# A change to a kernel

A Trainium2 kernel in Tile for eight cores. Each change is traced through the code before it is run; then its result is given, and at the end why.

## The inputs

From the reference program:

~~~python
kernel_name = 'mk_flamingo_gated_d2_seqx_r8_54fc59'
~~~

The reference program's inputs, by name, type and shape, before any split over the cores:

~~~text
x: bfloat16 [8, 128, 256]
fside_S2_0: bfloat16 [128]
ctx_2048: bfloat16 [8, 128, 256]
mask_Bx1x2048_fk1: bfloat16 [8, 1, 256]
g_xattn: bfloat16 [2]
g_ffn: bfloat16 [2]
L0_xattn_k: bfloat16 [16, 256]
L0_ffn_kernel: bfloat16 [256, 256]
L0_ffn_bias: bfloat16 [256]
L1_xattn_Wq: bfloat16 [128, 128]
L1_xattn_bq: bfloat16 [128]
L1_xattn_Wk: bfloat16 [128, 128]
L1_xattn_bk: bfloat16 [128]
L1_xattn_Wv: bfloat16 [128, 128]
L1_xattn_bv: bfloat16 [128]
L1_ffn_gate_w: bfloat16 [8, 256]
L1_ffn_w_gate: bfloat16 [8, 256, 176]
L1_ffn_w_up: bfloat16 [8, 256, 176]
L1_ffn_w_down: bfloat16 [8, 176, 256]
L1_ffn_sw_gate: bfloat16 [256, 704]
L1_ffn_sw_up: bfloat16 [256, 704]
L1_ffn_sw_down: bfloat16 [704, 256]
L1_ffn_shared_gate_w: bfloat16 [256, 1]
~~~

## The kernel

This version passes the check below.

~~~python
import numpy as np
import ml_dtypes
import concourse.bass as bass
from concourse import mybir
BF = mybir.dt.bfloat16
F16 = mybir.dt.float16
F32 = mybir.dt.float32
ALU = mybir.AluOpType
ACT = mybir.ActivationFunctionType
AX = mybir.AxisListType
P = 128
D = 256
NH0, HD0 = 16, 8
NH1 = 16
NE, FI, FS = 8, 176, 704
MAGIC = 12582912.0
EPS = 1e-5
def input_shard_spec():
    b = ("core_a", "core_b", "hbm")
    return {
        "x": (b, None, None),
        "ctx_2048": (b, None, None),
        "mask_Bx1x2048_fk1": (b, None, None),
    }
def _const_table():
    c = {}
    p = np.arange(P)
    c["exp"] = (p[:, None] % 32 == np.arange(256)[None, :] // 8).astype(float)
    c["tri"] = (p[:, None] + p[None, :] >= 127).astype(float)
    c["ex2"] = (p[:, None] % 16 == np.arange(P)[None, :] // 8).astype(float)
    c["m16"] = (p[:, None] // 16 == np.arange(8)[None, :]).astype(float)
    z = np.zeros((P, 240))
    for hh in range(2):
        for i in range(8):
            for j in range(8):
                z[hh * 64 + i * 8 + j, 112 + hh * 8 + j] = 1.0
    c["sel"] = z
    c["blk"] = (p[:, None] // 8 == p[None, :] // 8).astype(float)
    c["hm"] = ((p[:, None] // 8) % 4 == np.arange(4)[None, :]).astype(float)
    c["ones"] = np.ones((P, P))
    c["zero"] = np.zeros((P, P))
    off, o, cols = {}, 0, []
    for k, v in c.items():
        off[k] = (o, v.shape[1])
        o += v.shape[1]
        cols.append(v)
    return np.concatenate(cols, 1).astype(ml_dtypes.bfloat16), off
def kernel(tc, ins, outs):
    nc = tc.nc
    table, off = _const_table()
    cdram = nc.inline_tensor(table)
    with tc.sbuf_pool(name="work", bufs=1) as wp:
        def st(shape, dt, name, **kw):
            return wp.tile(shape, dt, name=name, **kw)
        every = st([P, 8, D], BF, "every")
        mine = st([P, D], BF, "mine")
        with tc.manual_schedule():
            _body(tc, nc, ins, st, off, cdram, mine)
        ov = outs[0][:, :, :].rearrange("r p f -> p r f")
        halves = [slice(0, 64), slice(64, P)]
        with tc.collective(replica_groups=[list(range(8))], shared_outs=[every[:]], sems=2) as cc:
            for n, hf in enumerate(halves):
                cc.remote_dma_broadcast_einops(every[hf], mine[hf], remote_sem=cc.sems[n], repeat="R p f -> S p R f")
            for n, hf in enumerate(halves):
                cc.wait_inc(cc.sems[n], 16, acquire=[every[hf]])
        for hf in halves:
            nc.sync.dma_start(out=ov[hf], in_=every[hf])
def _body(tc, nc, ins, st, off, cdram, mine):
    V_, S_, G_, T_, SY = nc.vector, nc.scalar, nc.gpsimd, nc.tensor, nc.sync
    x_sb = st([P, D], BF, "x_sb")
    c_sb = st([P, D], BF, "c_sb")
    NC1 = off["sel"][0]
    cst = st([P, NC1], BF, "cst")
    cs2 = st([P, off["zero"][0] - NC1], BF, "cs2")
    T_sb = st([P, NH0, D], BF, "T_sb")
    skip = st([P, 1], BF, "skip")
    gts = st([P, 4], BF, "gts")
    kd = ins["L0_xattn_k"][:, :]
    kscr = nc.dram_tensor("kscr", [8, 384], BF)
    kern = st([P, 2, D], BF, "kern")
    b0 = st([P, D], BF, "b0")
    b0c = st([P, 2], BF, "b0c")
    wqkv = st([P, 3, P], BF, "wqkv")
    bqk = st([P, 2], BF, "bqk")
    bv = st([1, P], BF, "bv")
    ms16 = st([P, 2], BF, "ms16")
    mrow = st([1, D], BF, "mrow")
    gw = st([9, D], BF, "gw")
    wg = st([P, NE, 2, FI], BF, "wg")
    wu = st([P, NE, 2, FI], BF, "wu")
    sg = st([P, 2, FS], BF, "sg")
    su = st([P, 2, FS], BF, "su")
    wd = st([P, 11, D], BF, "wd")
    sd = st([P, 6, D], BF, "sd")
    gx, gf, bb, mk = ins["g_xattn"][:], ins["g_ffn"][:], ins["L0_ffn_bias"][:], ins["mask_Bx1x2048_fk1"][0, 0, :]
    def C(k):
        o, n = off[k]
        return cst[:, o : o + n] if o < NC1 else cs2[:, o - NC1 : o - NC1 + n]
    def load_T(h, src, base, step):
        SY.dma_start(out=T_sb[:, h : h + 4, :], in_=bass.AP(tensor=src.tensor, offset=base, ap=[[1, P], [step, 4], [1, D]]))
    SY.dma_start(out=x_sb[:], in_=ins["x"][0, :, :])
    S_.dma_start(out=c_sb[:], in_=ins["ctx_2048"][0, :, :])
    ks = kscr[:, :]
    load_T(4, kd, 4 * D - 127, D)
    SY.dma_start(out=cst[:], in_=cdram[:, 0:NC1])
    load_T(8, kd, 8 * D - 127, D)
    SY.dma_start(
        out=bass.AP(tensor=ks.tensor, offset=P, ap=[[4 * 384, 2], [384, 4], [1, D]]),
        in_=bass.AP(tensor=kd.tensor, offset=0, ap=[[12 * D, 2], [D, 4], [1, D]]))
    SY.dma_start(out=kscr[:, 0:P], in_=cdram[0:8, off["zero"][0] : off["zero"][0] + P])
    SY.dma_start(out=kern[:], in_=ins["L0_ffn_kernel"][:, :].rearrange("(c p) f -> p c f", p=P))
    SY.dma_start(out=cs2[:], in_=cdram[:, NC1 : off["zero"][0]])
    load_T(12, ks, 4 * 384 + 1, 384)
    load_T(0, ks, 1, 384)
    SY.dma_start(out=b0[:], in_=bass.AP(tensor=bb.tensor, offset=0, ap=[[0, P], [1, D]]))
    SY.dma_start(out=b0c[:], in_=bass.AP(tensor=bb.tensor, offset=0, ap=[[1, P], [P, 2]]))
    for n, k in enumerate(["L1_xattn_Wq", "L1_xattn_Wk", "L1_xattn_Wv"]):
        SY.dma_start(out=wqkv[:, n, :], in_=ins[k][:, :])
    SY.dma_start(out=bqk[:, 0:1], in_=ins["L1_xattn_bq"][:].rearrange("(p o) -> p o", o=1))
    SY.dma_start(out=bqk[:, 1:2], in_=ins["L1_xattn_bk"][:].rearrange("(p o) -> p o", o=1))
    SY.dma_start(out=ms16[:], in_=bass.AP(tensor=mk.tensor, offset=mk.offset, ap=[[1, P], [P, 2]]))
    SY.dma_start(out=bv[:], in_=ins["L1_xattn_bv"][:].rearrange("(o p) -> o p", o=1))
    SY.dma_start(out=gw[0:8, :], in_=ins["L1_ffn_gate_w"][:, :])
    SY.dma_start(out=gw[8:9, :], in_=ins["L1_ffn_shared_gate_w"][:, :].rearrange("d o -> o d"))
    SY.dma_start(out=mrow[:], in_=ins["mask_Bx1x2048_fk1"][0, :, :])
    SY.dma_start(out=sg[:], in_=ins["L1_ffn_sw_gate"][:, :].rearrange("(p c) i -> p c i", c=2))
    SY.dma_start(out=su[:], in_=ins["L1_ffn_sw_up"][:, :].rearrange("(p c) i -> p c i", c=2))
    for w, k in ((wg, "L1_ffn_w_gate"), (wu, "L1_ffn_w_up")):
        SY.dma_start(out=w[:].rearrange("p e c i -> p e (c i)"), in_=ins[k][:, :, :].rearrange("e (p c) i -> p e (c i)", c=2))
    SY.dma_start(out=sd[:, 0:5, :], in_=ins["L1_ffn_sw_down"][0 : 5 * P, :].rearrange("(c p) h -> p c h", p=P))
    SY.dma_start(out=sd[0:64, 5, :], in_=ins["L1_ffn_sw_down"][5 * P : FS, :])
    SY.dma_start(
        out=wd[:], in_=ins["L1_ffn_w_down"][:, :, :].rearrange("e i h -> (e i) h").rearrange("(c p) h -> p c h", p=P)
    )
    nhalf = st([P, 1], F32, "nhalf")
    V_.memset(nhalf[:], -0.5)
    warm = st([P, 1], F32, "warm")
    S_.preload_act_table_set("natural_log_exp_and_others")
    eps = st([P, 1], F32, "eps")
    V_.memset(eps[:], EPS)
    ident = st([P, P], BF, "ident")
    identf = st([P, P], F32, "identf")
    zz = st([P, 2 * D], BF, "zz")
    V_.memset(zz[:], 0.0)
    G_.memset(ident[:], 1.0)
    G_.affine_select(
        out=ident[:], in_=ident[:], pattern=[[-1, P]], compare_op=ALU.is_equal, fill=0.0, base=0, channel_multiplier=1)
    G_.dma_start(out=skip[:], in_=ins["fside_S2_0"][:].rearrange("(p o) -> p o", o=1))
    G_.dma_start(out=gts[:, 0:2], in_=bass.AP(tensor=gx.tensor, offset=0, ap=[[0, P], [1, 2]]))
    G_.dma_start(out=gts[:, 2:4], in_=bass.AP(tensor=gf.tensor, offset=0, ap=[[0, P], [1, 2]]))
    V_.tensor_copy(out=identf[:], in_=ident[:])
    ident = ident[:]
    dcol = st([1, 8, 10], BF, "dcol")
    V_.memset(dcol[:], 0.0)
    V_.memset(dcol[:, :, 8:9], 1.0)
    magic = st([P, 2], F32, "magic")
    V_.memset(magic[:, 0:1], MAGIC)
    V_.memset(magic[:, 1:2], -MAGIC)
    def chunks(ap):
        return ap.rearrange("p (c m) -> p c m", c=2)
    def pow_rstd(var, rs, scale, nm):
        ve = st([P, 1], F32, "ve" + nm)
        G_.tensor_scalar(out=ve[:], in0=var, scalar1=scale, scalar2=EPS, op0=ALU.mult, op1=ALU.add)
        G_.tensor_tensor(out=rs[:], in0=ve[:], in1=nhalf[:], op=ALU.pow)
    def act_rstd(ss, rs):
        S_.activation(out=rs[:], in_=ss[:], func=ACT.Ln, scale=1.0 / D, bias=eps[:])
        S_.activation(out=rs[:], in_=rs[:], func=ACT.Exp, scale=-0.5)
    with (
        tc.psum_pool(name="ps_t", bufs=1) as ps_t,
        tc.psum_pool(name="ps_y", bufs=2) as ps_y,
        tc.psum_pool(name="ps_w", bufs=2) as ps_w,
    ):
        spare = ps_t.tile([P, 2 * D], F32, name="spare", tag="d")
        def busy(n):
            for _ in range(n):
                T_.matmul(spare[:], zz[:, 0:P], zz[:], start=True, stop=True)
        busy(6)
        s6 = st([P, 6], F32, "s6")
        mv = st([P, 2], F32, "mv")
        V_.bn_stats(out=s6[:], in_=x_sb[:])
        V_.bn_aggr(out=mv[:], in_=s6[:])
        v = st([P, 2, P], F32, "v")
        V_.tensor_scalar(out=v[:], in0=chunks(x_sb[:])[:, :, ::-1], scalar1=mv[:, 0:1], scalar2=None, op0=ALU.subtract)
        r0 = st([P, 1], F32, "r0")
        sr = st([P, 1], F32, "sr")
        pow_rstd(mv[:, 1:2], r0, 1.0, "0")
        G_.tensor_tensor(out=sr[:], in0=skip[:], in1=r0[:], op=ALU.mult)
        gt = st([P, 4], F32, "gt")
        cT_ps = ps_t.tile([P, 2, P], BF, name="cT_ps", tag="a")
        cT = st([P, 2, P], BF, "cT")
        cr = st([P, 2, P], BF, "cr")
        S_.copy(out=cr[:], in_=chunks(c_sb[:])[:, :, ::-1])
        for c in range(2):
            T_.transpose(cT_ps[:, c, :], cr[:, c, :], ident)
        S_.copy(out=cT[:], in_=cT_ps[:])
        vT_ps = ps_t.tile([P, 2, P], F32, name="vT_ps", tag="b")
        for c in range(2):
            T_.transpose(vT_ps[:, c, :], v[:, c, :], identf[:])
        busy(1)
        vT2 = spare[:, 0:64].rearrange("p (c d) -> p c d", c=2)
        for c in range(2):
            T_.transpose(vT2[:, c, :], v[0:32, c, :], identf[0:32, 0:32])
        vTs = st([P, 2, 32], F32, "vTs")
        ex2 = st([P, P], F32, "ex2")
        rm = st([P, 8], F32, "rm")
        rx = st([P, 8], F32, "rx")
        S_.copy(out=ex2[:], in_=C("ex2"))
        S_.copy(out=vTs[:], in_=vT2)
        x1r = st([P, 8, D], F32, "x1r")
        xps = {}
        def expand(t2):
            xps[t2] = xp = ps_w.tile([P, 2, D], F32, name="xp", tag="w")
            for n in range(2):
                eo = off["exp"][0] + n * P
                T_.matmul(xp[:, n, :], cst[16 * t2 : 16 * t2 + 32, eo : eo + P], c_sb[16 * t2 : 16 * t2 + 32, :], start=True, stop=True)
        def evac(t2):
            for n in range(2):
                S_.activation(out=x1r[:, t2 + n, :], in_=xps[t2][:, n, :], func=ACT.Copy, scale=rx[:, t2 + n : t2 + n + 1])
        expand(2)
        kv = st([P, 2, NH0, 8, 8], F16, "kv")
        def mkkv(eng, vT, h0, o):
            for c in range(2):
                eng.tensor_tensor(
                    out=kv[:, c, h0 : h0 + 4, :, :],
                    in0=vT[:, c, o : o + 32].rearrange("p (h i) -> p h i", i=8).unsqueeze(3).to_broadcast([P, 4, 8, 8]),
                    in1=cT[:, c, h0 * 8 : h0 * 8 + 32].rearrange("p (h j) -> p h j", j=8).unsqueeze(2).to_broadcast([P, 4, 8, 8]),
                    op=ALU.mult)
        mkkv(V_, vT_ps, 4, 32)
        V_.tensor_scalar(out=rm[:], in0=C("m16"), scalar1=r0[:], scalar2=None, op0=ALU.mult)
        rx_ps = ps_t.tile([P, 8], F32, name="rx_ps", tag="a")
        T_.matmul(rx_ps[:], ex2[:], rm[:], start=True, stop=True)
        S_.copy(out=rx[:], in_=rx_ps[:])
        evac(2)
        Tt = st([P, 8, P], BF, "Tt")
        tri = C("tri").unsqueeze(1).to_broadcast([P, 4, P])
        V_.tensor_tensor(out=Tt[:, 0:4, :], in0=T_sb[:, 4:8, 0:P], in1=tri, op=ALU.mult)
        G_.tensor_tensor(out=Tt[:, 4:8, :], in0=T_sb[:, 8:12, 0:P], in1=tri, op=ALU.mult)
        mkkv(V_, vT_ps, 8, 64)
        mkkv(V_, vT_ps, 12, 96)
        mkkv(G_, vTs, 0, 0)
        yx = st([P, 8, D], F16, "yx")
        def conv(t, y_ps, n):
            for hh in range(2):
                h = 2 * t + hh
                o = y_ps[hh * 64 : hh * 64 + 64, n, :]
                l0 = kv[:, 0, h, :, :].rearrange("p i j -> p (i j)")
                l1 = kv[:, 1, h, :, :].rearrange("p i j -> p (i j)")
                if 4 <= h < 12:
                    tr = Tt[:, h - 4, :]
                    T_.matmul(o[:, 0:P], l0, tr, start=True, stop=False, skip_group_check=True)
                    T_.matmul(o[:, P:D], l0, T_sb[:, h, P:D], start=False, stop=False, skip_group_check=True)
                else:
                    tr = T_sb[:, h, 0:P]
                    T_.matmul(o, l0, T_sb[:, h, :], start=True, stop=False, skip_group_check=True)
                T_.matmul(o[:, P:D], l1, tr, start=False, stop=True, skip_group_check=True)
        def gate(t, y_ps, n):
            V_.tensor_tensor(out=yx[:, t, :], in0=y_ps[:, n, :], in1=x1r[:, t, :], op=ALU.mult)
        acc = ps_t.tile([P, D], F32, name="acc", tag="c")
        def gather(t, first=False, last=False):
            so = off["sel"][0] - NC1
            T_.matmul(acc[:], cs2[:, so + 112 - 16 * t : so + 240 - 16 * t], yx[:, t, :], start=first, stop=last)
        def y_tile():
            return ps_y.tile([P, 2, D], F32, name="y_ps")
        expand(4)
        ya = y_tile()
        conv(2, ya, 0)
        conv(3, ya, 1)
        S_.activation(out=gt[:], in_=gts[:], func=ACT.Exp, scale=2.0)
        evac(4)
        gate(2, ya, 0)
        gate(3, ya, 1)
        vc = st([P, 2, P], F32, "vc")
        vx = st([P, 2, P], F16, "vx")
        G_.tensor_tensor(out=vc[:], in0=v[:][:, :, ::-1], in1=chunks(c_sb[:]), op=ALU.mult)
        G_.tensor_scalar(out=vx[:], in0=vc[:], scalar1=sr[:], scalar2=None, op0=ALU.mult)
        kT = ps_w.tile([P, 2, D], BF, name="kT", tag="w")
        for f in range(2):
            for c in range(2):
                T_.transpose(kT[:, f, c * P : (c + 1) * P], kern[:, c, f * P : (f + 1) * P], ident)
        kTs = st([P, 2, D], BF, "kTs")
        S_.copy(out=kTs[:], in_=kT[:])
        yb = y_tile()
        conv(4, yb, 0)
        conv(5, yb, 1)
        expand(6)
        evac(6)
        gather(2, first=True)
        gather(3)
        gate(4, yb, 0)
        gate(5, yb, 1)
        expand(0)
        evac(0)
        ya = y_tile()
        conv(6, ya, 0)
        conv(7, ya, 1)
        am = st([P, 4], F32, "am")
        ami = st([P, 4], F32, "ami")
        V_.tensor_reduce(out=am[:, 0:2], in_=kTs[:], axis=AX.X, op=ALU.max, apply_absolute_value=True)
        S_ps = ps_t.tile([P, D], F32, name="S_ps", tag="b")
        T_.matmul(S_ps[:], C("blk"), vx[:].rearrange("p c m -> p (c m)"), start=True, stop=True)
        gather(4)
        gather(5)
        yb = y_tile()
        conv(0, yb, 0)
        conv(1, yb, 1)
        gate(6, ya, 0)
        V_.tensor_scalar(out=am[:, 0:2], in0=am[:, 0:2], scalar1=1.0 / 127.0, scalar2=1e-35, op0=ALU.mult, op1=ALU.max)
        gate(7, ya, 1)
        V_.reciprocal(out=ami[:, 0:2], in_=am[:, 0:2])
        G_.tensor_scalar(out=gt[:], in0=gt[:], scalar1=1.0, scalar2=None, op0=ALU.add)
        V_.reciprocal(out=gt[:], in_=gt[:])
        G_.tensor_scalar(out=gt[:], in0=gt[:], scalar1=-2.0, scalar2=1.0, op0=ALU.mult, op1=ALU.add)
        z = st([P, D], F16, "z")
        V_.tensor_tensor(out=z[:], in0=S_ps[:], in1=c_sb[:], op=ALU.mult)
        gather(6)
        gather(7)
        T_.matmul(acc[:], ident, z[:], start=False, stop=False)
        gate(0, yb, 0)
        gate(1, yb, 1)
        V_.tensor_reduce(out=am[:, 2:3], in_=b0[:], axis=AX.X, op=ALU.max, apply_absolute_value=True)
        gather(0)
        gather(1, last=True)
        x1 = st([P, D], F32, "x1")
        sm1 = st([P, 1], F32, "sm1")
        nm1 = st([P, 1], F32, "nm1")
        V_.scalar_tensor_tensor(out=x1[:], in0=acc[:], scalar=gt[:, 0:1], in1=x_sb[:], op0=ALU.mult, op1=ALU.add, accum_out=sm1[:])
        V_.tensor_scalar(out=nm1[:], in0=sm1[:], scalar1=-1.0 / D, scalar2=None, op0=ALU.mult)
        V_.tensor_scalar(out=am[:, 2:3], in0=am[:, 2:3], scalar1=1.0 / 127.0, scalar2=1e-35, op0=ALU.mult, op1=ALU.max)
        qt = st([P, 2, D], F32, "qt")
        kq = st([P, 2, D], F16, "kq")
        for f in range(2):
            S_.activation(out=qt[:, f, :], in_=kTs[:, f, :], func=ACT.Identity, scale=ami[:, f : f + 1], bias=magic[:, 0:1])
            G_.tensor_scalar(out=qt[:, f, :], in0=qt[:, f, :], scalar1=MAGIC + 127.0, scalar2=MAGIC - 127.0, op0=ALU.min, op1=ALU.max)
            G_.tensor_scalar(out=kq[:, f, :], in0=qt[:, f, :], scalar1=-MAGIC, scalar2=am[:, f : f + 1], op0=ALU.add, op1=ALU.mult)
        wT_ps = ps_w.tile([P, 3, P], BF, name="wT_ps", tag="w")
        for n in range(3):
            T_.transpose(wT_ps[:, n, :], wqkv[:, n, :], ident)
        busy(2)
        wT = st([P, 3, P], BF, "wT")
        S_.copy(out=wT[:], in_=wT_ps[:])
        k_ps = ps_w.tile([P, D], F32, name="k_ps", tag="w")
        T_.matmul(k_ps[:], wT[:, 1, :], c_sb[:], start=True, stop=True)
        busy(4)
        rs1 = st([P, 1], F32, "rs1")
        vs1 = st([P, 1], F32, "vs1")
        sq = st([P, D], F32, "sq")
        S_.activation(out=sq[:], in_=x1[:], func=ACT.Square, bias=nm1[:], accum_out=vs1[:])
        act_rstd(vs1, rs1)
        xc = st([P, D + 1], F32, "xc")
        G_.memset(xc[:, D : D + 1], 127e-35)
        V_.tensor_scalar(out=xc[:, 0:D], in0=x1[:], scalar1=nm1[:], scalar2=None, op0=ALU.add)
        a0 = st([P, 4], F32, "a0")
        V_.reciprocal(out=ami[:, 2:3], in_=am[:, 2:3])
        V_.tensor_reduce(out=a0[:, 0:1], in_=xc[:], axis=AX.X, op=ALU.max, apply_absolute_value=True)
        V_.reciprocal(out=a0[:, 1:2], in_=a0[:, 0:1])
        qb = st([P, 2], F32, "qb")
        qbi = st([P, 2], F16, "qbi")
        b0f = st([P, D], F32, "b0f")
        G_.tensor_scalar(out=qb[:], in0=b0c[:], scalar1=ami[:, 2:3], scalar2=MAGIC, op0=ALU.mult, op1=ALU.add)
        G_.tensor_scalar(out=qb[:], in0=qb[:], scalar1=MAGIC + 127.0, scalar2=MAGIC - 127.0, op0=ALU.min, op1=ALU.max)
        G_.tensor_scalar(out=qbi[:], in0=qb[:], scalar1=-MAGIC, scalar2=None, op0=ALU.add)
        G_.tensor_scalar(out=a0[:, 2:3], in0=a0[:, 0:1], scalar1=rs1[:], scalar2=1.0 / 127.0, op0=ALU.mult, op1=ALU.mult)
        kqp = ps_t.tile([P, 2, D], F32, name="kqp", tag="a")
        for f in range(2):
            for c in range(2):
                T_.matmul(kqp[:, c, f * P : (f + 1) * P], kq[:, f, c * P : (c + 1) * P], ident, start=True, stop=True)
        kqd = st([P, 2, D], F16, "kqd")
        S_.copy(out=kqd[:], in_=kqp[:])
        q0 = st([P, D], F32, "q0")
        V_.tensor_scalar(out=q0[:], in0=xc[:, 0:D], scalar1=a0[:, 1:2], scalar2=1.0, op0=ALU.mult, op1=ALU.min)
        V_.tensor_scalar(out=q0[:], in0=q0[:], scalar1=127.0, scalar2=MAGIC, op0=ALU.mult, op1=ALU.add)
        qT_ps = ps_t.tile([P, 2, P], F32, name="qT_ps", tag="b")
        qT = st([P, 2, P], BF, "qT")
        for c in range(2):
            T_.transpose(qT_ps[:, c, :], q0[:, c * P : (c + 1) * P], identf[:])
        b0_ps = ps_w.tile([P, D], F32, name="b0_ps", tag="w")
        for c in range(2):
            T_.matmul(b0_ps[:, c * P : (c + 1) * P], qbi[:, c : c + 1].to_broadcast([P, P]), ident, start=True, stop=True)
        S_.activation(out=b0f[:], in_=b0_ps[:], func=ACT.Copy, scale=am[:, 2:3])
        V_.tensor_scalar(out=qT[:], in0=qT_ps[:], scalar1=-MAGIC, scalar2=-127.0, op0=ALU.add, op1=ALU.max)
        y2 = ps_t.tile([P, D], F32, name="y2", tag="c")
        for c in range(2):
            T_.matmul(y2[:], qT[:, c, :], kqd[:, c, :], start=(c == 0), stop=(c == 1))
        y = st([P, D], F32, "y")
        yr = st([P, D], F32, "yr")
        V_.scalar_tensor_tensor(out=y[:], in0=y2[:], scalar=a0[:, 2:3], in1=b0f[:], op0=ALU.mult, op1=ALU.add)
        V_.tensor_scalar(out=yr[:], in0=y[:], scalar1=0.0, scalar2=None, op0=ALU.max, op1=ALU.max, accum_out=a0[:, 3:4])
        e0 = st([P, 3], F32, "e0")
        V_.tensor_scalar(out=e0[:, 0:1], in0=a0[:, 3:4], scalar1=1.0 / 127.0, scalar2=1e-35, op0=ALU.mult, op1=ALU.max)
        V_.reciprocal(out=e0[:, 1:2], in_=e0[:, 0:1])
        bqkf = st([P, 2], F32, "bqkf")
        hmf = st([P, 2, 4], F32, "hmf")
        ms = st([P, 2], F32, "ms")
        tmr = st([1, D], BF, "tmr")
        negm = st([1, D], BF, "negm")
        V = st([P, 2, NH1, 10], F16, "V")
        G_.tensor_copy(out=ms[:], in_=ms16[:])
        G_.tensor_copy(out=bqkf[:], in_=bqk[:])
        G_.tensor_copy(out=hmf[:, 0, :], in_=C("hm"))
        G_.tensor_scalar(out=hmf[:, 1, :], in0=hmf[:, 0, :], scalar1=bqkf[:, 1:2], scalar2=None, op0=ALU.mult)
        G_.tensor_tensor(out=e0[:, 2:3], in0=e0[:, 0:1], in1=gt[:, 2:3], op=ALU.mult)
        V_.tensor_scalar(out=yr[:], in0=yr[:], scalar1=e0[:, 1:2], scalar2=127.0, op0=ALU.mult, op1=ALU.min)
        V_.tensor_scalar(out=yr[:], in0=yr[:], scalar1=MAGIC, scalar2=-MAGIC, op0=ALU.add, op1=ALU.add)
        x2 = st([P, D], F32, "x2")
        sm2 = st([P, 1], F32, "sm2")
        nm2 = st([P, 1], F32, "nm2")
        V_.scalar_tensor_tensor(out=x2[:], in0=yr[:], scalar=e0[:, 2:3], in1=x1[:], op0=ALU.mult, op1=ALU.add, accum_out=sm2[:])
        V_.tensor_scalar(out=nm2[:], in0=sm2[:], scalar1=-1.0 / D, scalar2=None, op0=ALU.mult)
        ones = C("ones")
        v_ps = ps_w.tile([P, 2, P], F32, name="v_ps", tag="w")
        for c in range(2):
            T_.matmul(v_ps[:, c, :], c_sb[:, c * P : (c + 1) * P], wT[:, 2, :], start=True, stop=False)
            T_.matmul(v_ps[:, c, :], ones[0:1, :], bv[:], start=False, stop=True)
        km = st([P, 4, D], F16, "km")
        for j in range(4):
            S_.activation(out=km[:, j, :], in_=k_ps[:], func=ACT.Identity, scale=hmf[:, 0, j : j + 1], bias=hmf[:, 1, j : j + 1])
        for c in range(2):
            S_.activation(
                out=V[:, c, :, 0:8], in_=v_ps[:, c, :].rearrange("p (h d) -> p h d", d=8), func=ACT.Copy, scale=ms[:, c : c + 1])
            G_.tensor_copy(out=V[:, c, :, 8:9], in_=ms[:, c : c + 1].unsqueeze(2).to_broadcast([P, NH1, 1]))
        gT_ps = ps_w.tile([P, 2, 10], BF, name="gT_ps", tag="w")
        for c in range(2):
            T_.transpose(gT_ps[:, c, 0:9], gw[:, c::2], ident[0:9, 0:9])
        busy(7)
        n2 = st([P, D], F16, "n2")
        vs2 = st([P, 1], F32, "vs2")
        rs2 = st([P, 1], F32, "rs2")
        wqr = st([P, P], F16, "wqr")
        S_.activation(out=sq[:], in_=x2[:], func=ACT.Square, bias=nm2[:], accum_out=vs2[:])
        gwT = st([P, 2, 9], BF, "gwT")
        V_.tensor_scalar(out=n2[:], in0=x2[:], scalar1=nm2[:], scalar2=None, op0=ALU.add)
        act_rstd(vs2, rs2)
        S_.copy(out=gwT[:], in_=gT_ps[:, :, 0:9])
        G_.tensor_scalar(out=tmr[:], in0=mrow[:], scalar1=-1e38, scalar2=1e38, op0=ALU.mult, op1=ALU.add)
        G_.tensor_scalar(out=tmr[:], in0=tmr[:], scalar1=1.0, scalar2=1e-30, op0=ALU.mult, op1=ALU.add)
        G_.tensor_scalar(out=negm[:], in0=mrow[:], scalar1=-1.0, scalar2=1e6 * np.sqrt(8.0), op0=ALU.add, op1=ALU.mult)
        V_.tensor_scalar(out=wqr[:], in0=wT[:, 0, :], scalar1=rs2[:], scalar2=None, op0=ALU.mult)
        q_ps = [ps_t.tile([P, P], F32, name="q_ps" + g, tag=g) for g in "bc"]
        q = st([P, D], F16, "q")
        for t in range(2):
            T_.matmul(q_ps[t][:], wqr[:], n2[:, t * P : (t + 1) * P], start=True, stop=True)
        V_.tensor_scalar(out=q[:, 0:P], in0=q_ps[0][:], scalar1=bqkf[:, 0:1], scalar2=None, op0=ALU.add)
        S_.activation(out=q[:, P:D], in_=q_ps[1][:], func=ACT.Identity, bias=bqkf[:, 0:1])
        busy(2)
    isq = 1.0 / np.sqrt(8.0)
    with (
        tc.psum_pool(name="ps_s", bufs=3, reuse_waits="tile") as ps_s,
        tc.psum_pool(name="ps_o", bufs=1, reuse_waits="tile") as ps_o,
        tc.sbuf_pool(name="pp", bufs=3) as pp,
    ):
        o_ps = [ps_o.tile([P, 2 * D], F32, name=f"o_ps{g}") for g in range(2)]
        ov = [o[:, 0:160].rearrange("p (t h e) -> p t h e", t=2, h=8) for o in o_ps]
        on = st([P, 2, NH1, 8], F16, "on")
        den = st([P, 2, NH1], F32, "den")
        NG = 8
        sps, pes = {}, {}
        def init():
            for g in range(2):
                for t in range(2):
                    T_.matmul(
                        ov[g][:, t, :, :], tmr[:, t * P : (t + 1) * P], dcol[:], start=True, stop=False, skip_group_check=True)
        def scores(k):
            j, gg = k // 2, k % 2
            s_ps = sps[k] = ps_s.tile([P, 2, 2, D], F32, name="s_ps")
            for c in range(2):
                for g2 in range(2):
                    r = 32 * (2 * gg + g2)
                    T_.matmul(s_ps[:, g2, c, :], km[r : r + 32, j, c * P : (c + 1) * P], q[r : r + 32, :], start=True, stop=True)
        def expo(k):
            pe = pes[k] = pp.tile([P, 2, 2, D], BF, name="pe")
            S_.activation(out=pe[:], in_=sps[k][:], func=ACT.Exp, scale=isq)
        def pv(k):
            j, gg = k // 2, k % 2
            for g2 in range(2):
                h = 4 * (2 * gg + g2) + j
                for t in range(2):
                    for c in range(2):
                        T_.matmul(
                            ov[gg][:, t, 4 * g2 + j, 0:9], pes[k][:, g2, c, t * P : (t + 1) * P], V[:, c, h, 0:9],
                            start=False, stop=(c == 1), skip_group_check=True)
        def norm(g, sl):
            n = len(range(*sl.indices(8)))
            hd = slice(8 * g + sl.start, 8 * g + sl.stop, sl.step)
            V_.reciprocal(out=den[:, :, hd], in_=ov[g][:, :, sl, 8:9].rearrange("p t h o -> p t (h o)"))
            V_.tensor_tensor(
                out=on[:, :, hd, :], in0=ov[g][:, :, sl, 0:8], in1=den[:, :, hd].unsqueeze(3).to_broadcast([P, 2, n, 8]), op=ALU.mult)
        def hs(k):
            return k % 2, slice(k // 2, k // 2 + 5, 4)
        qa = st([P, 2], F32, "qa")
        qk = st([P, 1], BF, "qk")
        bd = st([1, 1], F32, "bd")
        flag = st([1, 1], mybir.dt.int32, "flag")
        V_.tensor_reduce(out=qa[:, 0:1], in_=q[:], axis=AX.X, op=ALU.max, apply_absolute_value=True)
        V_.tensor_reduce(out=qa[:, 1:2], in_=km[:].rearrange("p j s -> p (j s)"), axis=AX.X, op=ALU.max, apply_absolute_value=True)
        V_.tensor_tensor(out=qk[:], in0=qa[:, 0:1], in1=qa[:, 1:2], op=ALU.mult)
        cen = st([P, 3 * P], F16, "cen")
        V_.memset(cen[:], -1.0 / D)
        V_.tensor_tensor(out=cen[:, P : 2 * P], in0=cen[:, P : 2 * P], in1=ident, op=ALU.add)
        x2c = st([P, D], F32, "x2c")
        V_.tensor_scalar(out=x2c[:], in0=x2[:], scalar1=nm2[:], scalar2=None, op0=ALU.add)
        for k in range(3):
            scores(k)
        init()
        for _ in range(8):
            T_.matmul(o_ps[0][:, D : 2 * D], zz[:, 0:P], zz[:, 0:D], start=True, stop=True, skip_group_check=True)
        T_.matmul(o_ps[1][0:1, D : D + P], qk[:], C("blk"), start=True, stop=True, skip_group_check=True)
        V_.tensor_reduce(out=bd[:], in_=o_ps[1][0:1, D : D + P], axis=AX.X, op=ALU.max)
        V_.tensor_scalar(out=flag[:], in0=bd[:], scalar1=60.0 / isq, scalar2=None, op0=ALU.is_le)
        E = mybir.EngineType
        for k in range(NG):
            expo(k)
            if k == 4:
                ok = nc.values_load(flag[0:1, 0:1], engines=[E.PE, E.DVE, E.Activation, E.Pool, E.SP], min_val=0, max_val=1)
            pv(k)
            if k + 3 < NG:
                scores(k + 3)
            for _ in range(2 if k < 6 else 0):
                T_.matmul(o_ps[k % 2][:, D : 2 * D], zz[:, 0:P], zz[:, 0:D], start=True, stop=True, skip_group_check=True)
            if k < NG - 1:
                norm(*hs(k))
        with tc.If(ok < 1, preferred_fallthrough_block=False):
            init()
            qm = st([P, 4, D], F16, "qm")
            V_.memset(qm[:], 0.0)
            for a in range(4):
                V_.tensor_copy(out=qm[32 * a : 32 * a + 32, a, :], in_=q[32 * a : 32 * a + 32, :])
            with tc.For_i(0, 4) as j:
                for a in range(4):
                    s_ps = ps_s.tile([P, 2, 2, D], F32, name="s_ps")
                    mx = st([P, 2], F32, "mx", bufs=2)
                    pr = st([P, 2, D], BF, "pr", bufs=2)
                    pT = st([P, 2, D], BF, "pT", bufs=2)
                    for t in range(2):
                        T_.matmul(s_ps[:, 0, t, :], qm[:, a, t * P : (t + 1) * P], km[:, bass.ds(j, 1), :], start=True, stop=False)
                        T_.matmul(s_ps[:, 0, t, :], ones[0:1, :], negm[:], start=False, stop=True)
                    V_.tensor_reduce(out=mx[:], in_=s_ps[:, 0, :, :], axis=AX.X, op=ALU.max)
                    V_.tensor_scalar(out=mx[:], in0=mx[:], scalar1=-isq, scalar2=None, op0=ALU.mult)
                    for t in range(2):
                        S_.activation(out=pr[:, t, :], in_=s_ps[:, 0, t, :], func=ACT.Exp, scale=isq, bias=mx[:, t : t + 1])
                    for t in range(2):
                        for c in range(2):
                            T_.matmul(s_ps[:, 1, t, c * P : (c + 1) * P], pr[:, t, c * P : (c + 1) * P], ident, start=True, stop=True)
                    V_.tensor_copy(out=pT[:], in_=s_ps[:, 1, :, :])
                    for t in range(2):
                        for c in range(2):
                            T_.matmul(
                                ov[a // 2][:, t, bass.ds(j + 4 * (a % 2), 1), 0:9], pT[:, t, c * P : (c + 1) * P], V[:, c, bass.ds(j + 4 * a, 1), 0:9],
                                start=False, stop=(c == 1), skip_group_check=True)
            for g in range(2):
                norm(g, slice(0, 8, 1))
        S_.activation(out=warm[:], in_=nhalf[:], func=ACT.Silu)
        norm(*hs(NG - 1))
        xq = ps_s.tile([P, 2, 2, D], F32, name="s_ps")
        ont = [on[:, t, :, :].rearrange("p h d -> p (h d)") for t in range(2)]
        for t in range(2):
            T_.matmul(xq[:, 0, 0, :], ont[t], cen[:, (1 - t) * P : (3 - t) * P], start=(t == 0), stop=(t == 1))
        for t in range(2):
            T_.matmul(xq[:, 1, 0, t * P : (t + 1) * P], ont[t], ident, start=True, stop=True)
        n3 = st([P, D], F16, "n3")
        x3 = st([P, D], F32, "x3")
        V_.scalar_tensor_tensor(out=n3[:], in0=xq[:, 0, 0, :], scalar=gt[:, 1:2], in1=x2c[:], op0=ALU.mult, op1=ALU.add)
        V_.scalar_tensor_tensor(out=x3[:], in0=xq[:, 1, 0, :], scalar=gt[:, 1:2], in1=x2[:], op0=ALU.mult, op1=ALU.add)
    with (
        tc.psum_pool(name="ps_f", bufs=1, reuse_waits="tile") as ps_f,
        tc.psum_pool(name="ps_g", bufs=2, reuse_waits="tile") as ps_g,
        tc.psum_pool(name="ps_u", bufs=3, reuse_waits="tile") as ps_u,
    ):
        vs3 = st([P, 1], F32, "vs3")
        rs = st([P, 3], F32, "rs3")
        S_.activation(out=sq[:], in_=n3[:], func=ACT.Square, accum_out=vs3[:])
        ve3 = st([P, 1], F32, "ve3")
        G_.tensor_scalar(out=ve3[:], in0=vs3[:], scalar1=1.0 / D, scalar2=EPS, op0=ALU.mult, op1=ALU.add)
        G_.tensor_tensor(out=rs[:, 0:1], in0=ve3[:], in1=nhalf[:], op=ALU.pow)
        G_.tensor_scalar(out=rs[:, 1:2], in0=rs[:, 0:1], scalar1=0.5, scalar2=None, op0=ALU.mult)
        G_.tensor_scalar(out=rs[:, 2:3], in0=rs[:, 0:1], scalar1=-0.5, scalar2=None, op0=ALU.mult)
        fb = ps_f.tile([P, 2 * D], F32, name="fb")
        f_ps, r_ps = fb[:, 0:D], fb[:, 0:9]
        spare = ps_f.tile([P, 2 * D], F32, name="spare", tag="t", bufs=2)
        def busy(n):
            for _ in range(n):
                T_.matmul(spare[:], zz[:, 0:P], zz[:], start=True, stop=True)
        busy(2)
        nT_ps = fb[:, D : 2 * D].rearrange("p (c m) -> p c m", c=2)
        for c in range(2):
            T_.matmul(nT_ps[:, c, :], n3[:, c::2], ident, start=True, stop=True)
        nT = st([P, 2, P], F16, "nT")
        V_.tensor_copy(out=nT[:], in_=nT_ps)
        busy(1)
        for c in range(2):
            T_.matmul(r_ps, nT[:, c, :], gwT[:, c, :], start=(c == 0), stop=(c == 1))
        m8 = st([P, 8], F32, "m8")
        nb = st([P, 1], F32, "nb")
        th = st([P, 9], F32, "th")
        cw = st([P, 9], F32, "cw")
        comb = st([P, 9], F32, "comb")
        V_.max(out=m8[:], in_=r_ps[:, 0:8])
        S_.activation(out=th[:, 8:9], in_=r_ps[:, 8:9], func=ACT.Tanh, scale=rs[:, 1:2])
        V_.tensor_scalar(out=nb[:], in0=m8[:, 0:1], scalar1=m8[:, 1:2], scalar2=rs[:, 2:3], op0=ALU.add, op1=ALU.mult)
        h = st([P, 2112], BF, "h")
        hT = st([P, 17, P], BF, "hT")
        order = [4, 5, 0, 1, 2, 3]
        spans = [(n * P, min(P, FS - n * P)) for n in range(6)] + [(FS + n * P, P) for n in range(11)]
        gps = {}
        def gu(n):
            grp = order[n]
            g_ps = ps_g.tile([P, 352], F32, name="g_ps")
            u_ps = ps_u.tile([P, 352], F32, name="u_ps")
            gps[n] = (g_ps, u_ps)
            for ps, wr, ws in ((g_ps, wg, sg), (u_ps, wu, su)):
                for c in range(2):
                    if grp < 4:
                        rhs = wr[:, 2 * grp : 2 * grp + 2, c, :]
                        dst = ps[:].rearrange("p (e i) -> p e i", e=2)
                    else:
                        rhs = ws[:, c, (grp - 4) * 352 : (grp - 3) * 352]
                        dst = ps[:]
                    T_.matmul(dst, nT[:, c, :], rhs, start=(c == 0), stop=(c == 1))
        def silu(n):
            sl = gps[n, 1] = st([P, 352], BF, "sl", bufs=3)
            S_.activation(out=sl[:], in_=gps[n][0][:], func=ACT.Silu, scale=rs[:, 0:1])
        def hmul(n):
            grp = order[n]
            pieces = [(0, 176, 2 * grp), (176, 352, 2 * grp + 1)] if grp < 4 else [(0, 352, 8)]
            for a, b, e in pieces:
                V_.scalar_tensor_tensor(
                    out=h[:, n * 352 + a : n * 352 + b], in0=gps[n][1][:, a:b], scalar=comb[:, e : e + 1], in1=gps[n, 1][:, a:b],
                    op0=ALU.mult, op1=ALU.mult)
        ends = [0] + [max(i + 1 for i, (a, w) in enumerate(spans) if a + w <= 352 * (n + 1)) for n in range(6)]
        tps = {}
        def flip(n):
            lo, hi = ends[n], ends[n + 1]
            t_ps = tps[n] = ps_f.tile([P, 4, P], BF, name="t_ps", tag="t", bufs=2)
            for i in range(lo, hi):
                a, w = spans[i]
                T_.transpose(t_ps[0:w, i - lo, :], h[:, a : a + w], ident)
        def fcopy(n, eng):
            lo, hi = ends[n], ends[n + 1]
            t_ps = tps[n]
            if lo <= 5 < hi:
                eng(out=hT[0:64, 5, :], in_=t_ps[0:64, 5 - lo, :])
                hi = 5
            eng(out=hT[:, lo:hi, :], in_=t_ps[:, 0 : hi - lo, :])
        def down(n):
            for i in range(ends[n], ends[n + 1]):
                w = spans[i][1]
                rhs = sd[0:w, i, :] if i < 6 else wd[:, i - 6, :]
                T_.matmul(f_ps, hT[0:w, i, :], rhs, start=(i == 0), stop=(i == 16))
        gu(0)
        gu(1)
        gu(2)
        V_.tensor_scalar(out=comb[:, 8:9], in0=th[:, 8:9], scalar1=1.0, scalar2=rs[:, 1:2], op0=ALU.add, op1=ALU.mult)
        silu(0)
        S_.activation(out=th[:, 0:8], in_=r_ps[:, 0:8], func=ACT.Tanh, scale=rs[:, 0:1], bias=nb[:])
        silu(1)
        hmul(0)
        hmul(1)
        V_.tensor_scalar(out=cw[:, 0:8], in0=th[:, 0:8], scalar1=1.0, scalar2=rs[:, 1:2], op0=ALU.add, op1=ALU.mult)
        V_.scalar_tensor_tensor(out=comb[:, 0:8], in0=r_ps[:, 0:8], scalar=m8[:, 1:2], in1=cw[:, 0:8], op0=ALU.is_ge, op1=ALU.mult)
        SC, VC = S_.copy, V_.tensor_copy
        flip(0)
        gu(3)
        silu(2)
        fcopy(0, SC)
        hmul(2)
        flip(1)
        gu(4)
        down(0)
        silu(3)
        fcopy(1, VC)
        hmul(3)
        flip(2)
        gu(5)
        down(1)
        silu(4)
        fcopy(2, SC)
        hmul(4)
        flip(3)
        down(2)
        silu(5)
        fcopy(3, SC)
        hmul(5)
        flip(4)
        down(3)
        fcopy(4, VC)
        flip(5)
        down(4)
        fcopy(5, SC)
        down(5)
        V_.scalar_tensor_tensor(out=mine[:], in0=f_ps, scalar=gt[:, 3:4], in1=x3[:], op0=ALU.mult, op1=ALU.add)
~~~

## The check

Each version is built for the chip and then run in the instruction-level simulator with its race detector on. The run must end, and the outputs must be finite and agree with the reference within bounds. A version can fail by a data race, a semaphore race, a deadlock, NaN or inf, wrong values, a read of memory that it has not written, or a refusal by the build. The simulator fills memory that was never written with NaN and refuses most reads of bytes that still belong to an earlier tile. Tile gives a tile its slot at its first write; tiles of one tag take their slots in the order in which the code first writes them, while other ready work may be reordered; a deadlock over slots is found when the kernel is built. The race detector takes semaphore waits and drains, with what follows from them, as order. Queue order serves between TensorE's matmuls and transposes, except in the row-tile case below; on another engine it does not order a compute instruction's write after an earlier compute instruction's read, whatever the distance. It also counts as data races, when nothing orders them, two engines on one PSUM bank and 32-partition quadrant, reads included; two matmuls from different row tiles of one tiling mode into one bank and quadrant; and two Pool instructions in which different Q7 cores both read or both write the same 16 partitions, the cores being counted from each operand's start partition. A wait on an engine's compute instruction covers its earlier compute instructions. Most reads of SBUF or PSUM bytes last written under another tensor's name are refused, padding included.

## Change 1, to the kernel above

~~~diff
--- before.py
+++ after.py
@@ -110,10 +110,10 @@
     SY.dma_start(out=kscr[:, 0:P], in_=cdram[0:8, off["zero"][0] : off["zero"][0] + P])
     SY.dma_start(out=kern[:], in_=ins["L0_ffn_kernel"][:, :].rearrange("(c p) f -> p c f", p=P))
     SY.dma_start(out=cs2[:], in_=cdram[:, NC1 : off["zero"][0]])
+    SY.dma_start(out=b0[:], in_=bass.AP(tensor=bb.tensor, offset=0, ap=[[0, P], [1, D]]))
+    SY.dma_start(out=b0c[:], in_=bass.AP(tensor=bb.tensor, offset=0, ap=[[1, P], [P, 2]]))
     load_T(12, ks, 4 * 384 + 1, 384)
     load_T(0, ks, 1, 384)
-    SY.dma_start(out=b0[:], in_=bass.AP(tensor=bb.tensor, offset=0, ap=[[0, P], [1, D]]))
-    SY.dma_start(out=b0c[:], in_=bass.AP(tensor=bb.tensor, offset=0, ap=[[1, P], [P, 2]]))
     for n, k in enumerate(["L1_xattn_Wq", "L1_xattn_Wk", "L1_xattn_Wv"]):
         SY.dma_start(out=wqkv[:, n, :], in_=ins[k][:, :])
     SY.dma_start(out=bqk[:, 0:1], in_=ins["L1_xattn_bq"][:].rearrange("(p o) -> p o", o=1))
@@ -197,15 +197,17 @@
         for c in range(2):
             T_.transpose(vT_ps[:, c, :], v[:, c, :], identf[:])
         busy(1)
-        vT2 = spare[:, 0:64].rearrange("p (c d) -> p c d", c=2)
-        for c in range(2):
-            T_.transpose(vT2[:, c, :], v[0:32, c, :], identf[0:32, 0:32])
-        vTs = st([P, 2, 32], F32, "vTs")
+        vT2 = spare[:, 0:128].rearrange("p (c d) -> p c d", c=2)
+        for c in range(2):
+            for n, r in enumerate((0, 96)):
+                T_.transpose(vT2[:, c, 32 * n : 32 * n + 32], v[r : r + 32, c, :], identf[r : r + 32, r : r + 32])
+        vTs = st([P, 2, 64], F32, "vTs")
         ex2 = st([P, P], F32, "ex2")
         rm = st([P, 8], F32, "rm")
         rx = st([P, 8], F32, "rx")
+        S_.copy(out=vTs[:], in_=vT2)
         S_.copy(out=ex2[:], in_=C("ex2"))
-        S_.copy(out=vTs[:], in_=vT2)
+        S_.activation(out=gt[:], in_=gts[:], func=ACT.Exp, scale=2.0)
         x1r = st([P, 8, D], F32, "x1r")
         xps = {}
         def expand(t2):
@@ -236,8 +238,14 @@
         V_.tensor_tensor(out=Tt[:, 0:4, :], in0=T_sb[:, 4:8, 0:P], in1=tri, op=ALU.mult)
         G_.tensor_tensor(out=Tt[:, 4:8, :], in0=T_sb[:, 8:12, 0:P], in1=tri, op=ALU.mult)
         mkkv(V_, vT_ps, 8, 64)
-        mkkv(V_, vT_ps, 12, 96)
+        mkkv(G_, vTs, 12, 32)
         mkkv(G_, vTs, 0, 0)
+        am = st([P, 4], F32, "am")
+        ami = st([P, 4], F32, "ami")
+        V_.tensor_reduce(out=am[:, 2:3], in_=b0[:], axis=AX.X, op=ALU.max, apply_absolute_value=True)
+        V_.tensor_scalar(out=gt[:], in0=gt[:], scalar1=1.0, scalar2=None, op0=ALU.add)
+        V_.reciprocal(out=gt[:], in_=gt[:])
+        V_.tensor_scalar(out=gt[:], in0=gt[:], scalar1=-2.0, scalar2=1.0, op0=ALU.mult, op1=ALU.add)
         yx = st([P, 8, D], F16, "yx")
         def conv(t, y_ps, n):
             for hh in range(2):
@@ -262,74 +270,72 @@
         def y_tile():
             return ps_y.tile([P, 2, D], F32, name="y_ps")
         expand(4)
+        evac(4)
         ya = y_tile()
         conv(2, ya, 0)
         conv(3, ya, 1)
-        S_.activation(out=gt[:], in_=gts[:], func=ACT.Exp, scale=2.0)
-        evac(4)
+        yb = y_tile()
+        conv(4, yb, 0)
+        conv(5, yb, 1)
         gate(2, ya, 0)
         gate(3, ya, 1)
         vc = st([P, 2, P], F32, "vc")
         vx = st([P, 2, P], F16, "vx")
         G_.tensor_tensor(out=vc[:], in0=v[:][:, :, ::-1], in1=chunks(c_sb[:]), op=ALU.mult)
         G_.tensor_scalar(out=vx[:], in0=vc[:], scalar1=sr[:], scalar2=None, op0=ALU.mult)
-        kT = ps_w.tile([P, 2, D], BF, name="kT", tag="w")
+        expand(6)
+        evac(6)
+        kT = ps_t.tile([P, 2, D], BF, name="kT", tag="a")
         for f in range(2):
             for c in range(2):
                 T_.transpose(kT[:, f, c * P : (c + 1) * P], kern[:, c, f * P : (f + 1) * P], ident)
-        kTs = st([P, 2, D], BF, "kTs")
-        S_.copy(out=kTs[:], in_=kT[:])
-        yb = y_tile()
-        conv(4, yb, 0)
-        conv(5, yb, 1)
-        expand(6)
-        evac(6)
+        busy(1)
+        gate(4, yb, 0)
+        gate(5, yb, 1)
         gather(2, first=True)
         gather(3)
-        gate(4, yb, 0)
-        gate(5, yb, 1)
         expand(0)
         evac(0)
         ya = y_tile()
         conv(6, ya, 0)
         conv(7, ya, 1)
-        am = st([P, 4], F32, "am")
-        ami = st([P, 4], F32, "ami")
-        V_.tensor_reduce(out=am[:, 0:2], in_=kTs[:], axis=AX.X, op=ALU.max, apply_absolute_value=True)
-        S_ps = ps_t.tile([P, D], F32, name="S_ps", tag="b")
-        T_.matmul(S_ps[:], C("blk"), vx[:].rearrange("p c m -> p (c m)"), start=True, stop=True)
+        V_.tensor_reduce(out=am[:, 0:2], in_=kT[:], axis=AX.X, op=ALU.max, apply_absolute_value=True)
+        V_.tensor_scalar(out=am[:, 0:3], in0=am[:, 0:3], scalar1=1.0 / 127.0, scalar2=1e-35, op0=ALU.mult, op1=ALU.max)
+        V_.reciprocal(out=ami[:, 0:3], in_=am[:, 0:3])
         gather(4)
         gather(5)
         yb = y_tile()
         conv(0, yb, 0)
         conv(1, yb, 1)
         gate(6, ya, 0)
-        V_.tensor_scalar(out=am[:, 0:2], in0=am[:, 0:2], scalar1=1.0 / 127.0, scalar2=1e-35, op0=ALU.mult, op1=ALU.max)
         gate(7, ya, 1)
-        V_.reciprocal(out=ami[:, 0:2], in_=am[:, 0:2])
-        G_.tensor_scalar(out=gt[:], in0=gt[:], scalar1=1.0, scalar2=None, op0=ALU.add)
-        V_.reciprocal(out=gt[:], in_=gt[:])
-        G_.tensor_scalar(out=gt[:], in0=gt[:], scalar1=-2.0, scalar2=1.0, op0=ALU.mult, op1=ALU.add)
+        S_ps = ps_t.tile([P, D], F32, name="S_ps", tag="b")
+        T_.matmul(S_ps[:], C("blk"), vx[:].rearrange("p c m -> p (c m)"), start=True, stop=True)
         z = st([P, D], F16, "z")
-        V_.tensor_tensor(out=z[:], in0=S_ps[:], in1=c_sb[:], op=ALU.mult)
         gather(6)
         gather(7)
+        gate(0, yb, 0)
+        V_.tensor_tensor(out=z[:], in0=S_ps[:], in1=c_sb[:], op=ALU.mult)
+        gather(0)
         T_.matmul(acc[:], ident, z[:], start=False, stop=False)
-        gate(0, yb, 0)
         gate(1, yb, 1)
-        V_.tensor_reduce(out=am[:, 2:3], in_=b0[:], axis=AX.X, op=ALU.max, apply_absolute_value=True)
-        gather(0)
         gather(1, last=True)
         x1 = st([P, D], F32, "x1")
         sm1 = st([P, 1], F32, "sm1")
         nm1 = st([P, 1], F32, "nm1")
+        xc = st([P, D + 1], F32, "xc")
+        G_.memset(xc[:, D : D + 1], 127e-35)
+        qb = st([P, 2], F32, "qb")
+        qbi = st([P, 2], F16, "qbi")
+        G_.tensor_scalar(out=qb[:], in0=b0c[:], scalar1=ami[:, 2:3], scalar2=MAGIC, op0=ALU.mult, op1=ALU.add)
+        G_.tensor_scalar(out=qb[:], in0=qb[:], scalar1=MAGIC + 127.0, scalar2=MAGIC - 127.0, op0=ALU.min, op1=ALU.max)
+        G_.tensor_scalar(out=qbi[:], in0=qb[:], scalar1=-MAGIC, scalar2=None, op0=ALU.add)
         V_.scalar_tensor_tensor(out=x1[:], in0=acc[:], scalar=gt[:, 0:1], in1=x_sb[:], op0=ALU.mult, op1=ALU.add, accum_out=sm1[:])
         V_.tensor_scalar(out=nm1[:], in0=sm1[:], scalar1=-1.0 / D, scalar2=None, op0=ALU.mult)
-        V_.tensor_scalar(out=am[:, 2:3], in0=am[:, 2:3], scalar1=1.0 / 127.0, scalar2=1e-35, op0=ALU.mult, op1=ALU.max)
         qt = st([P, 2, D], F32, "qt")
         kq = st([P, 2, D], F16, "kq")
         for f in range(2):
-            S_.activation(out=qt[:, f, :], in_=kTs[:, f, :], func=ACT.Identity, scale=ami[:, f : f + 1], bias=magic[:, 0:1])
+            S_.activation(out=qt[:, f, :], in_=kT[:, f, :], func=ACT.Identity, scale=ami[:, f : f + 1], bias=magic[:, 0:1])
             G_.tensor_scalar(out=qt[:, f, :], in0=qt[:, f, :], scalar1=MAGIC + 127.0, scalar2=MAGIC - 127.0, op0=ALU.min, op1=ALU.max)
             G_.tensor_scalar(out=kq[:, f, :], in0=qt[:, f, :], scalar1=-MAGIC, scalar2=am[:, f : f + 1], op0=ALU.add, op1=ALU.mult)
         wT_ps = ps_w.tile([P, 3, P], BF, name="wT_ps", tag="w")
@@ -346,19 +352,11 @@
         sq = st([P, D], F32, "sq")
         S_.activation(out=sq[:], in_=x1[:], func=ACT.Square, bias=nm1[:], accum_out=vs1[:])
         act_rstd(vs1, rs1)
-        xc = st([P, D + 1], F32, "xc")
-        G_.memset(xc[:, D : D + 1], 127e-35)
         V_.tensor_scalar(out=xc[:, 0:D], in0=x1[:], scalar1=nm1[:], scalar2=None, op0=ALU.add)
         a0 = st([P, 4], F32, "a0")
-        V_.reciprocal(out=ami[:, 2:3], in_=am[:, 2:3])
         V_.tensor_reduce(out=a0[:, 0:1], in_=xc[:], axis=AX.X, op=ALU.max, apply_absolute_value=True)
         V_.reciprocal(out=a0[:, 1:2], in_=a0[:, 0:1])
-        qb = st([P, 2], F32, "qb")
-        qbi = st([P, 2], F16, "qbi")
         b0f = st([P, D], F32, "b0f")
-        G_.tensor_scalar(out=qb[:], in0=b0c[:], scalar1=ami[:, 2:3], scalar2=MAGIC, op0=ALU.mult, op1=ALU.add)
-        G_.tensor_scalar(out=qb[:], in0=qb[:], scalar1=MAGIC + 127.0, scalar2=MAGIC - 127.0, op0=ALU.min, op1=ALU.max)
-        G_.tensor_scalar(out=qbi[:], in0=qb[:], scalar1=-MAGIC, scalar2=None, op0=ALU.add)
         G_.tensor_scalar(out=a0[:, 2:3], in0=a0[:, 0:1], scalar1=rs1[:], scalar2=1.0 / 127.0, op0=ALU.mult, op1=ALU.mult)
         kqp = ps_t.tile([P, 2, D], F32, name="kqp", tag="a")
         for f in range(2):
~~~

### Trace

1. Hunks in the diff's order.
 - `b0` and `b0c` loads move ahead of `load_T(12, ...)` and `load_T(0, ...)` on the SP queue.
 - `vT2` grows from `spare[:, 0:64]` to `spare[:, 0:128]` (tag "d", one bank). Four transposes replace two, from partitions 0:32 and 96:128 of `v`; `vTs` grows to [P, 2, 64].
 - The `vTs` copy goes ahead of the `ex2` copy, and the Exp into `gt` is issued here.
 - Heads 12 to 15 of `kv` move to `mkkv(G_, vTs, 12, 32)`; `am`, `ami`, the `b0` reduce and the `gt` arithmetic move up, the latter to VectorE.
 - `evac(4)` moves up, and `conv(4)` and `conv(5)` move ahead of the first gates.
 - `kT` moves from tag "w" to tag "a" of `ps_t`; `kTs` disappears; a `busy(1)` is added.
 - `am`/`ami` columns 0:3 are done together; `S_ps`, `z` and the gathers are reordered.
 - `xc`, its pad memset and the `qb`/`qbi` chain move up.

2. DMA moves. `b0` and `b0c` read only the input `L0_ffn_bias` and write fresh tiles. The `kscr` loads keep their place after both `kscr` writes, so their dependency is still traced. Nothing changes beyond issue order.

3. The transposes, run by hand. For c=0, n=0, r=0: `v[0:32, 0, :]` with `identf[0:32, 0:32]` gives a [128, 32] result at `spare` columns 0:32. For c=0, n=1, r=96: `v[96:128, 0, :]` with `identf[96:128, 96:128]` goes to columns 32:64. For c=1: columns 64:96 from partitions 0:32, then 96:128 from partitions 96:128. The shapes agree: `vT2` is [P, 2, 64], and `identf[96:128, 96:128]` is a 32×32 identity. Operand starts 0 and 96 are legal row positions.

4. Do those four share a PSUM bank? `spare` is [P, 512] fp32, exactly 2 KiB, one bank. The columns used are bytes 0 to 511 of it, over all 128 output partitions, hence all four quadrants. The contraction is 32 partitions, so the row tile follows the operands' start partition: row tile 0 for n=0 and row tile 96 for n=1. Both have 32 rows and 128 output columns, so it is one tiling mode.

5. Does anything order row tile 0's write against row tile 96's? They follow each other on TensorE with no instruction between that another engine must answer. No data passes between them: the inputs `v` and `identf` are both ready, and the columns are disjoint. Queue order is the only candidate. The Trainium skill's PSUM page states that different row tiles may not access one bank at the same time, that software must synchronise them, and that two such writes into one bank and quadrant raise the collision. The check names the same pair a data race and exempts it from queue order. Tile gives two TensorE instructions queue order only, which does not cover row tiles.

6. Was this already present in the passing kernel? There both transposes used `v[0:32, c, :]`, one row tile. `expand` uses rows 32:64, 64:96, 96:128 and 0:32, but each call writes its own `xp` tile. `scores` uses two row tiles per call, but `s_ps[:, g2, c, :]` with [2, D] fp32 per `g2` gives each row tile its own 2 KiB bank. The new lines are the first to put two row tiles in one bank. The suspicion in step 5 becomes a finding: three consecutive pairs collide (0 to 96, 96 to 0, 0 to 96).

7. Tag "a" afterwards. Its users are `cT_ps`, `rx_ps`, `kT`, `kqp`, first written in that order. `kT` waits for `S_.copy(out=rx[:], in_=rx_ps[:])`, issued earlier. `kqp` waits for the ScalarE reads of `kT`, and its `kq` operand needs those reads anyway. No cycle appears. Banks: four in `ps_t`, two in `ps_y`, two in `ps_w`, eight in all.

8. `kT` read directly from PSUM. The VectorE reduce and the ScalarE activation both read this bank, but the activation takes `ami[:, f : f + 1]`, which is made by VectorE after the reduce; that dependency orders them. Reads of bf16 from PSUM are legal for both engines.

9. Tag "w". The order now begins xp(2), xp(4), xp(6), xp(0), `wT_ps`, `k_ps`. Each reuse among these waits for an `evac` issued earlier on ScalarE. With `ps_y`, the second `ya` (convs 6, 7) waits for gates 2 and 3, which need `evac(2)` and `evac(4)`, both issued before.

10. Moved reads. `gt` is declared earlier and filled by Exp before VectorE reads it. `am[:, 0:3]` has columns 0:2 from the `kT` reduce and column 2 from the `b0` reduce before the scaling. `qb` reads `ami[:, 2:3]` after that reciprocal. `xc`'s pad column is written before the reduce over `xc[:]`. `mkkv(G_, vTs, 12, 32)` reads `vTs` columns 32:64, which the copy fills from partitions 96:128; GpSimd reads SBUF here, not PSUM.

11. The accumulation group on `acc` still opens with `gather(2, first=True)` and ends with `gather(1, last=True)`; the `z` matmul sits inside it. The sum is unchanged.

12. Weighing. The transposes into `spare` stand near the front of the program and lie on every schedule, since nothing separates row tiles 0 and 96 in that one bank. Values, slots and operands elsewhere hold. The forecast is a data race at the second `vT2` transpose, met before any other doubt.

Verdict before the run: it fails with a data race (chance of passing: 5 in 100).

### Result

The version failed with a data race.

~~~text
concourse.bass_interp.WorkerRaceCondition: Worker process crashed during simulation: 1 (exit code 1), 2 (exit code 1), 3 (exit code 1), 5 (exit code 1), 7 (exit code 1), 8 (exit code 1)
Worker 1 raised bass_rust.PsumBankConflict: PSUM bank conflict (core 0): PE WRITE(spare_185) and the earlier PE WRITE(spare_185) both use PSUM bank 0, partitions 0-31, and nothing orders them: the earlier instruction is PE instruction #21 and engine PE is only synchronized with PE instructions through #0. PSUM collision: two Tensor Engine matmuls from different row tiles (stationary operands at SBUF partitions 0 and 96, tiling mode 32x128) write the same PSUM bank quadrant (partitions 0-127 and 0-127) without ordering. The PE array runs different row tiles of one tiling mode concurrently; on t [cut]
Prior Instruction I-216 :  PE Matmult out=[dt.float32@spare_185_set:[[512, 128], [1, 32]]] in=[dt.float32@identf_161_set:[[128, 32], [1, 32]], dt.float32@v_196_set:[[256, 32], [1, 128]]] start_tensor_calc=True stop_tensor_calc=True is_transpose=True tile_size=(32, 128) tile_position=(0, 0)  layer=timed_kernel
Current Instruction I-217 :  PE Matmult out=[dt.float32@spare_185_set+32:[[512, 128], [1, 32]]] in=[dt.float32@identf_161_set+12384:[[128, 32], [1, 32]], dt.float32@v_196_set+24576:[[256, 32], [1, 128]]] start_tensor_calc=True stop_tensor_calc=True is_transpose=True tile_size=(32, 128) tile_position=(96, 0)  layer=timed_kernel
Prior Instruction Traceback:
File "kernel.py", line 58, in kernel
_body(tc, nc, ins, st, off, cdram, mine)
File "kernel.py", line 203, in _body
T_.transpose(vT2[:, c, 32 * n : 32 * n + 32], v[r : r + 32, c, :], identf[r : r + 32, r : r + 32])
~~~

## Why change 1 failed

Another version passed the same check. Against the failing version:

~~~diff
--- before.py
+++ after.py
@@ -197,15 +197,15 @@
         for c in range(2):
             T_.transpose(vT_ps[:, c, :], v[:, c, :], identf[:])
         busy(1)
-        vT2 = spare[:, 0:128].rearrange("p (c d) -> p c d", c=2)
-        for c in range(2):
-            for n, r in enumerate((0, 96)):
-                T_.transpose(vT2[:, c, 32 * n : 32 * n + 32], v[r : r + 32, c, :], identf[r : r + 32, r : r + 32])
+        vT2 = spare[:, 0:D].rearrange("p (c a d) -> p c a d", c=2, a=4)
+        for c in range(2):
+            T_.transpose(spare[:, c * P : (c + 1) * P], v[:, c, :], identf[:])
         vTs = st([P, 2, 64], F32, "vTs")
+        vTv = vTs[:].rearrange("p c (a d) -> p c a d", a=2)
         ex2 = st([P, P], F32, "ex2")
         rm = st([P, 8], F32, "rm")
         rx = st([P, 8], F32, "rx")
-        S_.copy(out=vTs[:], in_=vT2)
+        S_.copy(out=vTv, in_=vT2[:, :, 0::3, :])
         S_.copy(out=ex2[:], in_=C("ex2"))
         S_.activation(out=gt[:], in_=gts[:], func=ACT.Exp, scale=2.0)
         x1r = st([P, 8, D], F32, "x1r")
~~~

The change splits the small transpose in two: `for n, r in enumerate((0, 96))` issues `T_.transpose(vT2[:, c, 32 * n : 32 * n + 32], v[r : r + 32, c, :], ...)`. Operands starting at partition 0 use row tile 0, those at 96 use row tile 96, tiling mode 32x128. All four results land in the first 128 fp32 columns of `spare`, one 2 KiB bank, on all 128 partitions.

I-216, at `tile_position=(0, 0)`, and I-217, at `(96, 0)`, follow each other with nothing between. Tile gives two TensorE instructions queue order only. The deciding rule is in the message and on the Trainium skill's PSUM page: different row tiles may not write one bank and quadrant together, and software must order them. Disjoint columns do not help.

The repair's `T_.transpose(spare[:, c * P : (c + 1) * P], v[:, c, :], identf[:])` contracts over all 128 partitions, so no second row tile remains. `vT2[:, :, 0::3, :]` then takes blocks 0 and 3 of the four 32-column blocks, the same values for `vTs`. This cures the fault.

A chip would be harmed: the skill page reports, as measured, error 1004 for such writes at four or more fp32 columns per matmul, and each of these writes 32. This kernel itself was not run on one.

The trace in hindsight. The forecast was right. Steps 4 and 5 decided it: one bank, row tiles 0 and 96, queue order not enough. The reported pair, starts 0 and 96 with outputs at `spare` and `spare+32`, is step 12's "second `vT2` transpose". Step 6's three adjacent pairs recount correctly.

Step 6 holds for unordered pairs (the four `xp` tiles do share the two slots of tag "w", but each reuse waits for the earlier tile's ScalarE reader): the passing kernel's pair both read `v[0:32, c, :]`, so one row tile protected it, and `scores` gives each `g2` 2 × 256 × 4 = 2048 bytes, its own bank.

One clause of step 9 is false, without effect on the verdict: gates 2 and 3 read `x1r[:, 2, :]` and `x1r[:, 3, :]`, which `evac(2)` alone fills, while `evac(4)` serves gates 4 and 5. The doubts closed in steps 7 to 11, on tag "a", `kT` read in PSUM and the moved chains, concern lines that the passing version keeps; its pass agrees with them in the simulator.

To carry over. When a matmul or transpose is split by operand start partition, compare the row tiles, the tiling mode and the PSUM bank and quadrants of neighbouring outputs: different row tiles of one tiling mode in one bank and quadrant need an order stronger than the TensorE queue, even with disjoint columns.
